# Graph-attention kernel on raw Bass: PSUM placement of the prologue weight products and the waits before each x prefetch

A Trainium2 kernel in raw Bass, reviewed for correctness before it was run.

## The reference

~~~python
import numpy as np
import jax
import jax.numpy as jnp
def _softmax(x, axis=-1):
    return jax.nn.softmax(x, axis=axis)
def _gelu(x):
    return jax.nn.gelu(x, approximate=True)
def _silu(x):
    return jax.nn.silu(x)
def _sigmoid(x):
    return jax.nn.sigmoid(x)
def _layernorm(x, axis=-1, eps=1e-05):
    m = jnp.mean(x, axis=axis, keepdims=True)
    v = jnp.var(x, axis=axis, keepdims=True)
    return (x - m) / jnp.sqrt(v + eps)
def _scatter_add(tgt, idx, src, axis=0):
    return tgt.at[idx].add(src)
def _segment_sum(src, seg, n):
    return jax.ops.segment_sum(src, seg, n)
kernel_name = 'mk_adj_seq_d1_adj_r2_ac45ef'
def setup_inputs(seed: int=0):
    np.random.seed(seed)
    _w = jnp.asarray
    def _rec_inputs():
        import jax
        import jax.numpy as jnp
        _gk = jax.random.key(seed)
        x = -0.0005207 + 1.001 * jax.random.normal(jax.random.fold_in(_gk, 1), (8, 2048, 128), jnp.float32)
        _w = (1.0 + jnp.arange(2048, dtype=jnp.float32)) ** (-0.5)
        _w = _w / _w.mean()
        _pij = jnp.clip(0.000976562 * _w[:, None] * _w[None, :], 0.0, 1.0)
        _a = jax.random.uniform(jax.random.fold_in(_gk, 2), (8, 2048, 2048)) < _pij
        _a = jnp.logical_or(_a, jnp.eye(2048, dtype=bool))
        _af = _a.astype(jnp.float32)
        _af = _af * jax.random.uniform(jax.random.fold_in(_gk, 3), (8, 2048, 2048), jnp.float32, 0.05, 1)
        adj = _af
        return (x, adj)
    x, adj = _rec_inputs()
    def _L0_gnn_setup():
        import jax, jax.numpy as jnp
        import numpy as np
        ALPHA = 0.2
        key = jax.random.key(seed)
        ks = jax.random.split(key, 6)
        B, N, F_IN, F_OUT = (4, 2048, 128, 128)
        return {'input': jax.random.normal(ks[0], (B, N, F_IN), dtype=jnp.float32), 'adj': jax.random.uniform(ks[1], (B, N, N), dtype=jnp.float32), 'W': jax.random.normal(ks[2], (F_IN, F_OUT), dtype=jnp.float32) * (np.sqrt(2.0) / np.sqrt(F_IN)), 'a1': jax.random.normal(ks[3], (F_OUT, 1), dtype=jnp.float32) * 0.1, 'a2': jax.random.normal(ks[4], (F_OUT, 1), dtype=jnp.float32) * 0.1, 'bias': jax.random.normal(ks[5], (N, F_OUT), dtype=jnp.float32) * 0.02}
    _L0_gnn_all = _L0_gnn_setup()
    _L0_gnn_in = {k: v for k, v in _L0_gnn_all.items() if k in ('W', 'a1', 'a2', 'bias')}
    del _L0_gnn_all
    return {'x': x, 'adj': adj, 'L0_gnn_W': _L0_gnn_in['W'], 'L0_gnn_a1': _L0_gnn_in['a1'], 'L0_gnn_a2': _L0_gnn_in['a2'], 'L0_gnn_bias': _L0_gnn_in['bias']}
def reference(x, adj, L0_gnn_W, L0_gnn_a1, L0_gnn_a2, L0_gnn_bias):
    import jax
    import jax.numpy as jnp
    def _L0_gnn_ref(input, adj, W, a1, a2, bias):
        import jax, jax.numpy as jnp
        import numpy as np
        ALPHA = 0.2
        h = jnp.einsum('bnf,fo->bno', input, W)
        f1 = h @ a1
        f2 = h @ a2
        e = f1 + jnp.swapaxes(f2, 1, 2)
        e = jnp.where(e >= 0, e, ALPHA * e)
        attention = jax.nn.softmax(adj * e, axis=1)
        h_prime = jnp.einsum('bij,bjo->bio', attention, h) + bias[None, :, :]
        return h_prime + input
    x = _L0_gnn_ref(x, adj, L0_gnn_W, L0_gnn_a1, L0_gnn_a2, L0_gnn_bias)
    return x
_drawn_inputs = setup_inputs
def setup_inputs(seed=0):
    import zlib
    import numpy as np
    out = dict(_drawn_inputs(seed))
    spreads = {}
    factors = {'L0_gnn_a1': 3.197, 'L0_gnn_a2': 2.793, 'L0_gnn_bias': 2.837}
    for name, (base, spread) in spreads.items():
        noise = np.random.default_rng([zlib.crc32(name.encode()), seed]).standard_normal(out[name].shape)
        drawn = base * np.exp(spread * noise) if base else spread * noise
        out[name] = jnp.asarray(drawn.astype(out[name].dtype))
    for name, factor in factors.items():
        out[name] = (out[name] * factor).astype(out[name].dtype)
    return out
~~~

## The kernel before

This version failed with a data race:

~~~text
PsumBankConflict: PSUM bank conflict (core 0): Activation READ(side_ps) and the earlier PE WRITE(side_ps) both use PSUM bank 7, partitions 0-31, and nothing orders them: the earlier instruction is PE instruction #3 and engine Activation is only synchronized with PE instructions through #2. Two engines may not access one 2048-byte PSUM bank within the same 32-partition quadrant at the same time, reads included and whether or not their bytes overlap (here partitions 0-127 on PE and 0-127 on Activation): the bank is one single-ported RAM per partition and the hardware does not arbitrate. On trn2 the NEFF runs to completion and NRT reports TRAINIUM_NC_ERROR_TYPE_PSUM_COLLISION (NRT_EXEC_COMPLETED_WITH_ERR, code 1004), a colliding read can return corrupted data and a colliding Activation or DVE write is mostly dropped; measured for every pairing of a PE write, an Activation read or write and a DVE read or write in one block, clean across quadrants and across banks. Order the two with a semaphore wait, or put them on different banks. (neuron-cc's scheduler fences such pairs, in a pass concourse does not run; Tile serializes the accesses to each PSUM bank.)
Prior Instruction I-2331 :  PE Matmult out=[dt.float32@side_ps_set+128:[[512, 128], [1, 128]]] in=[dt.float32@wT_set:[[128, 128], [1, 128]], dt.float32@a12_set+1:[[2, 128], [0, 128]]] start_tensor_calc=True stop_tensor_calc=True tile_size=(128, 128) tile_position=(0, 0)  update:S[wa_made]++1
[cut]
~~~

~~~python
from contextlib import ExitStack
import concourse.bass as bass
from concourse import mybir
ALU = mybir.AluOpType
ACT = mybir.ActivationFunctionType
AX_X = mybir.AxisListType.X
F32 = mybir.dt.float32
P = 128
CHUNK = 512
SLOPE = 0.2
NEG_BIG = -3.4028234663852886e38
AT_BANKS = 3
BLOCK_BUFS = 4
UNIT_COLS = 256
UNIT_BUFS = 4
def gat_kernel(
    nc: bass.Bass,
    x: bass.AP,
    adj: bass.AP,
    W: bass.AP,
    a1: bass.AP,
    a2: bass.AP,
    bias: bass.AP,
    out: bass.AP,
):
    B, N, F = x.shape
    O = W.shape[1]
    assert F == P and O == P and N % CHUNK == 0
    BLOCKS = N // P
    CHUNKS = N // CHUNK
    PER_CHUNK = CHUNK // P
    AT_PER_BATCH = BLOCKS * CHUNKS
    UNITS = N // UNIT_COLS
    PER_UNIT = UNIT_COLS // P
    assert UNITS % UNIT_BUFS == 0 and BLOCKS % BLOCK_BUFS == 0
    at_bank = [i % AT_BANKS for i in range(AT_PER_BATCH)]
    def chunk_before(i):
        j = i - 1
        while at_bank[j % AT_PER_BATCH] != at_bank[i]:
            j -= 1
        return j
    O_PIECES = [(1 + q // 2, q % 2, "O", q) for q in range(CHUNKS)]
    F_PIECES = [(11 + q // 2, q % 2, "F", q) for q in range(CHUNKS)]
    FIRST_ADD = BLOCKS - 1 - CHUNKS
    PER_BODY = len(O_PIECES) + len(F_PIECES)
    DOTS = [(kind, q) for q in range(CHUNKS) for kind in range(2)]
    assert len(DOTS) + 3 <= F_PIECES[0][0] and F_PIECES[-1][0] + 2 < BLOCKS
    def pieces(first, last):
        found = ([] if first else O_PIECES) + ([] if last else F_PIECES)
        return sorted(found)
    def side_base(b):
        if isinstance(b, int) and b == 0:
            return 0
        if isinstance(b, int) and b == B:
            return PER_BODY * (b - 1)
        return PER_BODY * b - len(O_PIECES)
    HALVES = [slice(0, BLOCKS // 2), slice(BLOCKS // 2, BLOCKS)]
    def dots_before(b):
        return BLOCKS + 2 * BLOCKS * b
    adj_units = adj.rearrange("b (t p) (u c) -> b u p t c", p=P, c=UNIT_COLS)
    x_rows = x.rearrange("b (t p) f -> b p t f", p=P)
    out_rows = out.rearrange("b (t p) f -> b p t f", p=P)
    bias_rows = bias.rearrange("(t p) f -> p t f", p=P)
    with ExitStack() as ctx:
        def sb(name, shape):
            return ctx.enter_context(nc.sbuf_tensor(name, shape, F32))
        def psum(name, shape):
            return ctx.enter_context(nc.psum_tensor(name, shape, F32))
        def sem(name):
            return ctx.enter_context(nc.semaphore(name))
        adj_sb = sb("adj_sb", [P, UNIT_BUFS, BLOCKS, UNIT_COLS])
        block = sb("block", [P, BLOCK_BUFS, N])
        f1_all = sb("f1_all", [P, 2, N])
        f_new = sb("f_new", [P, 2, BLOCKS])
        f2_all = sb("f2_all", [P, 2, BLOCKS])
        x_in = sb("x_in", [P, 2, BLOCKS, F])
        products = sb("products", [P, 2, BLOCKS, F])
        bias_sb = sb("bias_sb", [P, BLOCKS, F])
        yT_sb = sb("yT_sb", [P, N])
        out_sb = sb("out_sb", [P, BLOCKS, O])
        xn = sb("xn", [P, 2, F])
        chunk_max = sb("chunk_max", [P, 2, CHUNKS])
        neg_max = sb("neg_max", [P, 2, 1])
        z_sum = sb("z_sum", [P, 2, 1])
        z_inv = sb("z_inv", [P, 2, 1])
        ident = sb("ident", [P, P])
        w_sb = sb("w_sb", [P, O])
        wa_rows = sb("wa_rows", [P, 2, F])
        wT = sb("wT", [P, P])
        a12 = sb("a12", [P, 2])
        yT_ps = psum("yT_ps", [P, CHUNKS, CHUNK])
        at_ps = psum("at_ps", [P, AT_BANKS, CHUNK])
        side_ps = psum("side_ps", [P, CHUNK])
        weights_landed = sem("weights_landed")
        bias_landed = sem("bias_landed")
        x_landed = sem("x_landed")
        x_added = sem("x_added")
        multiplied = sem("multiplied")
        dots_done = sem("dots_done")
        first_f1 = sem("first_f1")
        f2_copied = sem("f2_copied")
        adj_landed = [sem(f"adj_landed{i}") for i in range(UNIT_BUFS)]
        zeroed = sem("zeroed")
        ident_ready = sem("ident_ready")
        wT_made = sem("wT_made")
        wT_copied = sem("wT_copied")
        wa_made = sem("wa_made")
        wa_ready = sem("wa_ready")
        adj_transposed = sem("adj_transposed")
        t_done = sem("t_done")
        e_done = sem("e_done")
        s_done = sem("s_done")
        max_done = sem("max_done")
        exp_done = sem("exp_done")
        inv_done = sem("inv_done")
        xn_done = sem("xn_done")
        mm_done = sem("mm_done")
        yT_copied = sem("yT_copied")
        first_made = sem("first_made")
        first_drained = [sem("first_drained_act"), sem("first_drained_dve")]
        side_made = sem("side_made")
        side_drained = sem("side_drained")
        out_stored = sem("out_stored")
        code = ctx.enter_context(nc.Block())
        def batches(eng, body):
            body(0, True, False)
            with eng.Fori(1, B - 1) as b:
                body(b, False, False)
            body(B - 1, False, True)
        def wait(eng, s, value):
            if not isinstance(value, int) or value > 0:
                eng.wait_ge(s, value)
        def parity(b):
            return b % 2
        def first_piece(q):
            return f1_all[:, 0, q * CHUNK:(q + 1) * CHUNK], yT_ps[:, q, :]
        def quarter(q):
            return slice(q * PER_CHUNK, (q + 1) * PER_CHUNK)
        @code.sync
        def _(sp):
            sp.dma_start(w_sb[:], W).then_inc(weights_landed, 16)
            sp.dma_start(a12[:, 0:1], a1).then_inc(weights_landed, 16)
            sp.dma_start(a12[:, 1:2], a2).then_inc(weights_landed, 16)
            for half in HALVES:
                sp.dma_start(x_in[:, 0, half], x_rows[0, :, half]).then_inc(x_landed, 16)
            def load_adj(b, m, wait_for):
                if wait_for is not None:
                    sp.wait_ge(adj_transposed, wait_for)
                sp.dma_start(adj_sb[:, m % UNIT_BUFS], adj_units[b, m]).then_inc(
                    adj_landed[m % UNIT_BUFS], 16)
            def load_x(b, first):
                halves = [(x_in[:, parity(b), half], x_rows[b, :, half]) for half in HALVES]
                if not first:
                    xn_count, added_count = BLOCKS * (b - 1), CHUNKS * (b - 1)
                    sp.wait_ge(xn_done, xn_count)
                    sp.wait_ge(x_added, added_count)
                for buffer, rows in halves:
                    sp.dma_start(buffer, rows).then_inc(x_landed, 16)
            def store_out(b):
                sp.wait_ge(side_drained, side_base(b + 1) + len(O_PIECES))
                sp.dma_start(out_rows[b], out_sb[:]).then_inc(out_stored, 16)
            per_unit = PER_UNIT * CHUNKS
            def load_batch(b, first, last):
                for m in range(UNITS):
                    count = b * UNITS + m - UNIT_BUFS + 1
                    if not first and m == 6:
                        store_out(b - 1)
                    load_adj(b, m, None if first and m < UNIT_BUFS else count * per_unit)
                    if first and m == 1:
                        for half in HALVES:
                            sp.dma_start(bias_sb[:, half], bias_rows[:, half]).then_inc(bias_landed, 16)
                    if not last and m == 2:
                        load_x(b + 1, first)
            batches(sp, load_batch)
            for q in range(CHUNKS):
                sp.wait_ge(side_drained, side_base(B) + q + 1)
                rows = slice(q * PER_CHUNK, (q + 1) * PER_CHUNK)
                sp.dma_start(out_rows[B - 1, :, rows], out_sb[:, rows]).then_inc(out_stored, 16)
            sp.wait_ge(out_stored, 16 * (B - 1 + CHUNKS))
        @code.gpsimd
        def _(pool):
            pool.memset(ident[:], 0.0).then_inc(zeroed, 1)
            pool.wait_ge(zeroed, 1)
            pool.affine_select(out=ident[:], in_=ident[:], compare_op=ALU.not_equal, fill=1.0, base=0,
                               pattern=[[-1, P]], channel_multiplier=1).then_inc(ident_ready, 1)
            def multiply(b, kind, q):
                if (kind, q) == DOTS[0]:
                    pool.wait_ge(x_landed, 32 * (b + 1))
                wa = wa_rows[:, kind:kind + 1, :].broadcast_to([P, PER_CHUNK, F])
                pool.tensor_tensor(products[:, kind, quarter(q), :], x_in[:, parity(b), quarter(q), :], wa,
                                   ALU.mult).then_inc(multiplied, 1)
            def copy_f2(b, dots):
                pool.wait_ge(dots_done, dots)
                pool.tensor_copy(f2_all[:, parity(b), :], f_new[:, 1, :]).then_inc(f2_copied, 1)
            def add_bias(b, q):
                pool.tensor_tensor(out_sb[:, quarter(q), :], x_in[:, parity(b), quarter(q), :],
                                   bias_sb[:, quarter(q), :], ALU.add).then_inc(x_added, 1)
            pool.wait_ge(wa_ready, 2)
            pool.wait_ge(x_landed, 32)
            for q in range(CHUNKS):
                multiply(0, 1, q)
            copy_f2(0, dots_before(0))
            pool.wait_ge(bias_landed, 32)
            def body(b, first, last):
                for n in range(BLOCKS):
                    k = BLOCKS * b + n
                    if n == FIRST_ADD:
                        wait(pool, out_stored, 16 * b)
                    pool.wait_ge(inv_done, k + 1)
                    wait(pool, mm_done, CHUNKS * (k - 1))
                    pool.tensor_tensor(xn[:, n % 2, :], x_in[:, parity(b), n, :],
                                       z_inv[:, n % 2, :].broadcast_to([P, F]), ALU.mult).then_inc(xn_done, 1)
                    if not last:
                        if 1 <= n <= len(DOTS):
                            multiply(b + 1, *DOTS[n - 1])
                        elif n == len(DOTS) + 2:
                            copy_f2(b + 1, dots_before(b + 1))
                    if FIRST_ADD <= n < FIRST_ADD + CHUNKS:
                        add_bias(b, n - FIRST_ADD)
            batches(pool, body)
        @code.scalar
        def _(act):
            def spread_f1(b, part, count):
                act.wait_ge(side_made, count)
                act.copy(f1_all[:, parity(b), part * CHUNK:(part + 1) * CHUNK], side_ps[:]
                         ).then_inc(side_drained, 1)
            def sum_dots(kind, q, count):
                act.wait_ge(multiplied, count)
                for r in range(q * PER_CHUNK, (q + 1) * PER_CHUNK):
                    product = products[:, kind, r, :]
                    act.activation(product, product, ACT.Identity, bias=0.0, scale=1.0,
                                   accum_out=f_new[:, kind, r:r + 1]).then_inc(dots_done, 1)
            def add_f(b, n, count):
                wait(act, mm_done, CHUNKS * (count - BLOCK_BUFS + 1))
                act.activation(block[:, n % BLOCK_BUFS, :], f1_all[:, parity(b), :], ACT.Identity,
                               bias=f2_all[:, parity(b), n:n + 1], scale=1.0).then_inc(t_done, 1)
            act.wait_ge(wT_made, 1)
            act.copy(wT[:], side_ps[:, 0:P]).then_inc(wT_copied, 1)
            for kind in range(2):
                act.wait_ge(wa_made, kind + 1)
                act.copy(wa_rows[:, kind, :], side_ps[:, kind * F:(kind + 1) * F]).then_inc(wa_ready, 1)
            for q in range(CHUNKS):
                sum_dots(1, q, q + 1)
            for q in range(0, CHUNKS, 2):
                act.wait_ge(first_made, q + 1)
                act.copy(*first_piece(q)).then_inc(first_drained[0], 1)
            for engine in range(2):
                act.wait_ge(first_drained[engine], CHUNKS // 2)
            act.wait_ge(f2_copied, 1)
            add_f(0, 0, 0)
            add_f(0, 1, 1)
            def body(b, first, last):
                todo = [(step, place, kind, part, i) for i, (step, place, kind, part)
                        in enumerate(pieces(first, last))]
                def side(step, place):
                    for s, p, kind, part, i in todo:
                        if (s, p) == (step, place) and kind == "F":
                            spread_f1(b + 1, part, side_base(b) + i + 1)
                for n in range(BLOCKS):
                    k = BLOCKS * b + n
                    side(n - 1, 1)
                    if n + 2 < BLOCKS:
                        add_f(b, n + 2, k + 2)
                    elif not last:
                        if n + 2 == BLOCKS:
                            act.wait_ge(side_drained, side_base(b) + len(todo))
                            act.wait_ge(f2_copied, b + 2)
                        add_f(b + 1, n + 2 - BLOCKS, k + 2)
                    act.wait_ge(max_done, k + 1)
                    wait(act, inv_done, k - 1)
                    E = block[:, n % BLOCK_BUFS, :]
                    act.activation(E, E, ACT.Exp, bias=neg_max[:, n % 2, :], scale=1.0,
                                   accum_out=z_sum[:, n % 2, :]).then_inc(exp_done, 1)
                    side(n, 0)
                    if not last and 2 <= n < 2 + len(DOTS):
                        sum_dots(*DOTS[n - 2], CHUNKS + len(DOTS) * b + n - 1)
                    if n == 0 and not first:
                        copy_yT(b - 1)
            def copy_yT(b):
                for c in range(CHUNKS // 2):
                    act.wait_ge(mm_done, CHUNKS * (BLOCKS * b + BLOCKS - 1) + c + 1)
                    act.copy(yT_sb[:, c * CHUNK:(c + 1) * CHUNK], yT_ps[:, c, :]).then_inc(yT_copied, 1)
            batches(act, body)
            copy_yT(B - 1)
        @code.vector
        def _(dve):
            def leaky(n, count):
                dve.wait_ge(t_done, count + 1)
                t = block[:, n % BLOCK_BUFS, :]
                dve.scalar_tensor_tensor(out=t, in0=t, scalar=SLOPE, in1=t, op0=ALU.mult,
                                         op1=ALU.max).then_inc(e_done, 1)
            def add_residual(b, part, count):
                dve.wait_ge(side_made, count)
                dve.wait_ge(x_added, CHUNKS * b + part + 1)
                rows = out_sb[:, quarter(part), :]
                dve.tensor_tensor(rows, side_ps[:].rearrange("p (r o) -> p r o", o=O), rows, ALU.add
                                  ).then_inc(side_drained, 1)
            def copy_yT(b):
                for c in range(CHUNKS // 2, CHUNKS):
                    dve.wait_ge(mm_done, CHUNKS * (BLOCKS * b + BLOCKS - 1) + c + 1)
                    dve.tensor_copy(yT_sb[:, c * CHUNK:(c + 1) * CHUNK], yT_ps[:, c, :]).then_inc(yT_copied, 1)
            def invert(n, count):
                dve.wait_ge(exp_done, count + 1)
                wait(dve, xn_done, count - 1)
                dve.reciprocal(z_inv[:, n % 2, :], z_sum[:, n % 2, :]).then_inc(inv_done, 1)
            counts = [dve.alloc_register(f"chunk_count{i}") for i in range(2)]
            dve.reg_mov(counts[0], AT_PER_BATCH + 1)
            dve.wait_ge(wa_ready, 1)
            dve.wait_ge(x_landed, 32)
            for r in range(BLOCKS):
                dve.tensor_tensor_reduce(products[:, 0, r, :], x_in[:, 0, r, :], wa_rows[:, 0, :], 1.0, 0.0,
                                         ALU.mult, ALU.add, f_new[:, 0, r:r + 1]).then_inc(first_f1, 1)
            for q in range(1, CHUNKS, 2):
                dve.wait_ge(first_made, q + 1)
                dve.tensor_copy(*first_piece(q)).then_inc(first_drained[1], 1)
            leaky(0, 0)
            def body(b, first, last):
                todo = [(step, place, kind, part, i) for i, (step, place, kind, part)
                        in enumerate(pieces(first, last))]
                def side(step, place):
                    for s, p, kind, part, i in todo:
                        if (s, p) == (step, place) and kind == "O":
                            add_residual(b - 1, part, side_base(b) + i + 1)
                static = first or last
                for n in range(BLOCKS):
                    k = BLOCKS * b + n
                    dve.wait_ge(e_done, k + 1)
                    for c in range(CHUNKS):
                        at = n * CHUNKS + c
                        if static:
                            dve.wait_ge(adj_transposed, CHUNKS * k + c + 1)
                        else:
                            dve.wait_ge(adj_transposed, counts[at % 2])
                            dve.reg_add(counts[(at + 1) % 2], counts[at % 2], 1)
                        chunk = block[:, n % BLOCK_BUFS, c * CHUNK:(c + 1) * CHUNK]
                        dve.tensor_tensor_reduce(chunk, at_ps[:, at_bank[at], :], chunk, 1.0, NEG_BIG,
                                                 ALU.mult, ALU.max, chunk_max[:, n % 2, c:c + 1]
                                                 ).then_inc(s_done, 1)
                        if c == 0 and not (first and n == 0):
                            invert((n - 1) % BLOCKS, k - 1)
                    side(n - 1, 1)
                    dve.wait_ge(s_done, CHUNKS * (k + 1))
                    wait(dve, exp_done, k - 1)
                    dve.tensor_reduce(neg_max[:, n % 2, :], chunk_max[:, n % 2, :], AX_X, ALU.max,
                                      negate=True).then_inc(max_done, 1)
                    if not (last and n == BLOCKS - 1):
                        leaky((n + 1) % BLOCKS, k + 1)
                    if n == 0 and not first:
                        copy_yT(b - 1)
                    side(n, 0)
            batches(dve, body)
            invert(BLOCKS - 1, B * BLOCKS - 1)
            copy_yT(B - 1)
            for q in range(CHUNKS):
                add_residual(B - 1, q, side_base(B) + q + 1)
        @code.tensor
        def _(pe):
            def transpose_chunk(b, n, c):
                m, half = n // PER_UNIT, n % PER_UNIT
                at = n * CHUNKS + c
                if c == 0 and half == 0:
                    pe.wait_ge(adj_landed[m % UNIT_BUFS], 16 * (UNITS // UNIT_BUFS * b + m // UNIT_BUFS + 1))
                wait(pe, s_done, AT_PER_BATCH * b + chunk_before(at) + 1)
                for r in range(PER_CHUNK):
                    last = pe.transpose(at_ps[:, at_bank[at], r * P:(r + 1) * P],
                                        adj_sb[:, m % UNIT_BUFS, c * PER_CHUNK + r, half * P:(half + 1) * P],
                                        ident[:])
                last.then_inc(adj_transposed, 1)
            def multiply_chunk(b, n, c):
                count = BLOCKS * b + n
                if c == 0:
                    pe.wait_ge(xn_done, count + 1)
                if n == 0:
                    wait(pe, yT_copied, CHUNKS * b)
                pe.matmul(yT_ps[:, c, :], xn[:, n % 2, :], block[:, n % BLOCK_BUFS, c * CHUNK:(c + 1) * CHUNK],
                          start=(n == 0), stop=(n == BLOCKS - 1)).then_inc(mm_done, 1)
            def spread(part, bank):
                for i in range(PER_CHUNK):
                    r = part * PER_CHUNK + i
                    last = pe.transpose(bank[:, i * P:(i + 1) * P], f_new[:, 0, r:r + 1].broadcast_to([P, P]),
                                        ident[:])
                return last
            def side_piece(b, kind, part, count):
                wait(pe, side_drained, count - 1)
                if kind == "F":
                    if part == 0:
                        pe.wait_ge(dots_done, dots_before(b))
                    spread(part, side_ps).then_inc(side_made, 1)
                else:
                    if part == 0:
                        pe.wait_ge(yT_copied, CHUNKS * (b + 1))
                    for i in range(PER_CHUNK):
                        r = part * PER_CHUNK + i
                        last = pe.matmul(side_ps[:, i * P:(i + 1) * P], yT_sb[:, r * P:(r + 1) * P], w_sb[:],
                                         start=True, stop=True)
                    last.then_inc(side_made, 1)
            pe.wait_ge(ident_ready, 1)
            pe.wait_ge(weights_landed, 48)
            pe.transpose(side_ps[:, 0:P], w_sb[:], ident[:]).then_inc(wT_made, 1)
            pe.wait_ge(wT_copied, 1)
            for kind in range(2):
                pe.matmul(side_ps[:, kind * F:(kind + 1) * F], a12[:, kind:kind + 1].broadcast_to([P, P]), wT[:],
                          start=True, stop=True).then_inc(wa_made, 1)
            for q in range(CHUNKS):
                pe.wait_ge(first_f1, PER_CHUNK * (q + 1))
                spread(q, yT_ps[:, q, :]).then_inc(first_made, 1)
            for c in range(AT_BANKS):
                transpose_chunk(0, 0, c)
            for engine in range(2):
                pe.wait_ge(first_drained[engine], CHUNKS // 2)
            pe.wait_ge(wa_ready, 2)
            def body(b, first, last):
                todo = [(step, place, kind, part, i) for i, (step, place, kind, part)
                        in enumerate(pieces(first, last))]
                def side(step, place):
                    for s, p, kind, part, i in todo:
                        if (s, p) == (step, place):
                            side_piece(b - 1 if kind == "O" else b + 1, kind, part, side_base(b) + i + 1)
                for n in range(BLOCKS):
                    transpose_chunk(b, n, CHUNKS - 1)
                    for c in range(CHUNKS):
                        if n > 0:
                            multiply_chunk(b, n - 1, c)
                        elif not first:
                            multiply_chunk(b - 1, BLOCKS - 1, c)
                        if c < CHUNKS - 1:
                            if n + 1 < BLOCKS:
                                transpose_chunk(b, n + 1, c)
                            elif not last:
                                transpose_chunk(b + 1, 0, c)
                        if c == 1:
                            side(n, 0)
                    side(n, 1)
            batches(pe, body)
            for c in range(CHUNKS):
                multiply_chunk(B - 1, BLOCKS - 1, c)
            for q in range(CHUNKS):
                side_piece(B - 1, "O", q, side_base(B) + q + 1)
_INS = ["x", "adj", "L0_gnn_W", "L0_gnn_a1", "L0_gnn_a2", "L0_gnn_bias"]
def kernel(**inputs):
    import numpy as _np
    import concourse.bacc as _bacc
    from concourse import mybir as _mybir
    from concourse.bass_utils import run_bass_kernel_spmd as _run
    nc = _bacc.Bacc("TRN2", target_bir_lowering=False, num_devices=1)
    arrays, args = {}, []
    for name in _INS:
        a = _np.ascontiguousarray(inputs[name])
        arrays[f"in_{name}_dram"] = a
        args.append(nc.dram_tensor(f"in_{name}_dram", a.shape, _mybir.dt.from_np(a.dtype), kind="ExternalInput").ap())
    args.append(nc.dram_tensor("out_0_dram", tuple(inputs["x"].shape), F32, kind="ExternalOutput").ap())
    gat_kernel(nc, *args)
    r = _run(nc, [arrays], core_ids=[0])
    return r.results[0]["out_0_dram"]
~~~

## The change

The kernel computes one graph-attention layer over eight batches. It transposes adjacency blocks on the PE, builds and normalises the scores on the Vector, Scalar and GpSimd engines, and accumulates the weighted x in PSUM before the final product with W. This edit puts the two prologue products W·a1 and W·a2 in separate banks of `at_ps`, so that the Activation copy of one does not share a bank with the PE write of the other. PE waits for both copies before the first adjacency transposes reuse those banks. The x prefetch now waits until every earlier waiter on `x_landed` has passed and drops a wait that `xn_done` already implies.

~~~diff
--- before.py
+++ after.py
@@ -148,15 +148,15 @@
                     sp.wait_ge(adj_transposed, wait_for)
                 sp.dma_start(adj_sb[:, m % UNIT_BUFS], adj_units[b, m]).then_inc(
                     adj_landed[m % UNIT_BUFS], 16)
             def load_x(b, first):
-                halves = [(x_in[:, parity(b), half], x_rows[b, :, half]) for half in HALVES]
-                if not first:
-                    xn_count, added_count = BLOCKS * (b - 1), CHUNKS * (b - 1)
-                    sp.wait_ge(xn_done, xn_count)
-                    sp.wait_ge(x_added, added_count)
-                for buffer, rows in halves:
-                    sp.dma_start(buffer, rows).then_inc(x_landed, 16)
+                if first:
+                    sp.wait_ge(first_f1, 1)
+                    sp.wait_ge(multiplied, 1)
+                else:
+                    sp.wait_ge(xn_done, BLOCKS * (b - 1))
+                for half in HALVES:
+                    sp.dma_start(x_in[:, parity(b), half], x_rows[b, :, half]).then_inc(x_landed, 16)
             def store_out(b):
                 sp.wait_ge(side_drained, side_base(b + 1) + len(O_PIECES))
                 sp.dma_start(out_rows[b], out_sb[:]).then_inc(out_stored, 16)
             per_unit = PER_UNIT * CHUNKS
@@ -237,9 +237,9 @@
             act.wait_ge(wT_made, 1)
             act.copy(wT[:], side_ps[:, 0:P]).then_inc(wT_copied, 1)
             for kind in range(2):
                 act.wait_ge(wa_made, kind + 1)
-                act.copy(wa_rows[:, kind, :], side_ps[:, kind * F:(kind + 1) * F]).then_inc(wa_ready, 1)
+                act.copy(wa_rows[:, kind, :], at_ps[:, kind, 0:F]).then_inc(wa_ready, 1)
             for q in range(CHUNKS):
                 sum_dots(1, q, q + 1)
             for q in range(0, CHUNKS, 2):
                 act.wait_ge(first_made, q + 1)
@@ -398,18 +398,18 @@
             pe.wait_ge(weights_landed, 48)
             pe.transpose(side_ps[:, 0:P], w_sb[:], ident[:]).then_inc(wT_made, 1)
             pe.wait_ge(wT_copied, 1)
             for kind in range(2):
-                pe.matmul(side_ps[:, kind * F:(kind + 1) * F], a12[:, kind:kind + 1].broadcast_to([P, P]), wT[:],
+                pe.matmul(at_ps[:, kind, 0:F], a12[:, kind:kind + 1].broadcast_to([P, P]), wT[:],
                           start=True, stop=True).then_inc(wa_made, 1)
             for q in range(CHUNKS):
                 pe.wait_ge(first_f1, PER_CHUNK * (q + 1))
                 spread(q, yT_ps[:, q, :]).then_inc(first_made, 1)
+            pe.wait_ge(wa_ready, 2)
             for c in range(AT_BANKS):
                 transpose_chunk(0, 0, c)
             for engine in range(2):
                 pe.wait_ge(first_drained[engine], CHUNKS // 2)
-            pe.wait_ge(wa_ready, 2)
             def body(b, first, last):
                 todo = [(step, place, kind, part, i) for i, (step, place, kind, part)
                         in enumerate(pieces(first, last))]
                 def side(step, place):
~~~

## The check

The check is the build for the chip, then a run in the instruction-level simulator with its race detector on. The run must end, and the outputs must be finite and agree with the reference within bounds. The ways it can end:

A. it passes
B. a data race: two accesses to the same memory (SBUF, PSUM or DRAM) that nothing orders, a PSUM bank conflict among them
C. a semaphore race: a wait that different increments can meet, or an increment or clear that is not ordered with a wait and can change what the wait sees
D. deadlock or hang: instructions wait on each other for ever, whether the build finds the cycle, the simulator stops, or the run times out
E. NaN or inf turns up in an output or on the way
F. wrong values: finite, but they differ from the reference by more than the check allows
G. a read of memory that was never written or still holds another tile's data, or an access out of bounds
H. the build refuses the kernel: no space, an operand or instruction that the hardware rules do not allow, or a check of the builder such as low-precision accumulation
I. the chip stops the program with an error

## The review, before the run

Sizes: B=8, 16 blocks, 4 chunks. `yT_ps` holds PSUM banks 0–3, `at_ps` 4–6 and `side_ps` 7.

**Reported conflict.** The products now go to `at_ps[:, kind, 0:F]`, banks 4 and 5. Activation reads bank 4 after `wa_made` 1 while PE may write bank 5, and afterwards PE writes only banks 0–3. `pe.wait_ge(wa_ready, 2)` now precedes the first `transpose_chunk`, so banks 4 and 5 are free by then. The `side_ps` read for `wT` is closed by `pe.wait_ge(wT_copied, 1)`. The first F piece, which waits for `side_drained` 0, is therefore safe. The moved wait closes no cycle, because the Activation copies need only `wa_made`.

**`x_landed`.** DVE and Pool both wait for 32. Batch 1's DMAs are issued only after `first_f1` 1 and `multiplied` 1, so both waits have passed. For a later batch b, `xn_done` ≥ 16(b-1) follows Pool's wait for 32·b at n=1 of body b-2. No wait can be met by a mixture of increments.

**`x_in` reuse without `x_added`.** This place deserves the least trust. The old batch's `add_bias` runs at n=11..14, after which Pool issues xn for n=15, and that instruction makes the 16th increment. Waiting for it covers the earlier Pool reads, provided Pool completion is in order. Each Q7 core takes its instructions in order, and the race message also counts "through #" an instruction. DVE's prologue reads are covered through `inv_done`.

**`at_ps` rotation.** `at_bank[63]` is 0. `chunk_before` gives -1, -3, -1 for at=0, 1, 2 (at=2 reaches index 62, so -2), and i-3 from there on. The waits are thus `s_done` ≥ 64b, 64b-2 and 64b-1, each naming the last reader of that bank.

**`side_ps`.** Piece i waits for `side_drained` i-1, which totally orders the DVE and Activation increments. Bases are 0, 4, 12, …, 52, then 56, and the final count is 60. These agree in PE, DVE, Activation and SP.

**`yT_ps` / `yT_sb`.** PE waits for both `first_drained` semaphores, then `yT_copied` 4b. Two engines increment `yT_copied`, but every wait asks for a full batch. `yT_sb` is rewritten only after `mm_done` values that follow the O matmuls in PE order.

**Small buffers.**
- `block`: `mm_done` ≥ 4(count-3).
- `xn`: `mm_done` ≥ 4(k-1).
- `z_sum`: `inv_done` ≥ k-1.
- `z_inv`: `xn_done` ≥ count-1.
- `neg_max`: `exp_done` ≥ k-1.
- Same-engine reads on DVE wait on `e_done` and `s_done`.

**Dots.** 16 in the prologue plus 32 per body matches `dots_before`. Activation's rewrite of `f_new` follows `first_made`/`first_drained` in batch 0, then `side_made` and `f2_copied`. Pool's rewrite of `products` follows its `dots_done` wait.

**DMA semaphores.** Each `adj_landed` reload waits until the buffer's previous unit is fully transposed. `out_stored` is 16 per batch, then four quarters: 16·(7+4)=176. Pool waits 16b before refilling `out_sb`.

**Register counts.** `counts[0]` starts at 65 for batch 1, chunk 0; 64 alternations per batch return to register 0.

**Deadlock.** PE step 2 needs O1 drained. DVE does that after block 2's chunks, whose last transpose opened the step. F pieces at steps 11–12 drain similarly on Activation. SP's `load_x` stalls `load_adj(b, 3)`, but xn 15 needs only unit 0 of body b, already loaded. In body 0 it needs only prologue work.

**Numerics and space.** Softmax runs along the free axis i with the maximum subtracted, and `(att @ x) @ W` equals the reference. All work is fp32. SBUF use is about 172 KiB per partition. Every byte read was written first.

The earlier run stopped in the prologue, so the steady state had not been exercised. That is the main remaining doubt.

A 81%, B 6%, C 4%, D 3%, E 1%, F 3%, G 1%, H 1%, I 0%.

Forecast: A.

## The result

The version passed the check.

## Why

The tool message decides the main point. In the earlier version Activation read `side_ps` while PE was writing `out=[dt.float32@side_ps_set+128:...` from `a12_set+1`. That operand and offset identify the `kind` 1 matmul, which met the copy of `kind` 0 in bank 7. The wait `act.wait_ge(wa_made, kind + 1)` was right for the bytes, but for `kind` 0 it ordered only the first of two matmuls into one bank.

**Separate banks.** `yT_ps` takes four banks, `at_ps` three and `side_ps` one, so `at_ps[:, kind, 0:F]` is bank 4 for `kind` 0 and bank 5 for `kind` 1. While Activation copies bank 4, PE may write bank 5; while it copies bank 5, PE may write banks 0–3 in `spread`. Each copy waits for the only prologue matmul into its bank.

**Reuse of banks 4 and 5.** The next writers are `transpose_chunk(0, 0, c)` for c = 0, 1, 2. Their `s_done` targets are 0, -2 and -1, so `wait` emits nothing for them. The moved line `pe.wait_ge(wa_ready, 2)` orders them after the copies.

Left at its old place, it would have come too late. `first_f1` covers the `kind` 0 copy, because DVE first waits for `wa_ready` 1. Nothing on PE's path would have covered the `kind` 1 copy, so chunk 1 could write bank 5 during that read (not run).

**`side_ps` after the move.** Activation's only prologue read there is the `wT` copy, and `pe.wait_ge(wT_copied, 1)` precedes everything later on PE. The first F piece waits for a `side_drained` count of 0, which is no wait, but that line already orders it.

**`x_landed`.** DVE and Pool both wait for 32, and each half of a load adds 16. Batch 1's loads now follow `sp.wait_ge(first_f1, 1)` and `sp.wait_ge(multiplied, 1)`, each of which is raised after its engine passed that wait. For b ≥ 2, `xn_done` ≥ 16(b-1) comes after Pool's wait for 32b at n = 1 of body b-2.

Without the two first-batch waits, batch 1's increments could help to meet a wait meant for batch 0. The earlier version had no such wait, but its run stopped at the bank conflict, so that fault was not shown.

**`x_in` without `x_added`.** `FIRST_ADD` is 16 - 1 - 4 = 11, so the bias adds run at n = 11 to 14. The 16th `xn_done` of the batch comes from n = 15, later on the same engine. Had `FIRST_ADD` been 12, the last add would follow that increment and the next load could overwrite its input (not run).

**No new cycle.** SP at m = 2 of batch b waits for the last `xn` of batch b-1. The `invert` behind it needs one transposed chunk of batch b, from unit 0, already requested at m = 0. In batch 0 the two waits need only prologue work.

The earlier run shows the conflict that the separate banks remove. The evidence does not settle whether the other parts of the edit were needed, since the run took them together. No run with one part left out is shown.

## On a chip

The pass leaves open whether `x_in` may be reloaded on the strength of Pool's last `xn` increment; the Trainium skill's "GPSIMD Engine Reference" supports it, since each core takes instructions in order and completion needs all eight cores. The accuracy of `Exp` is also open: the Trainium skill's "ScalarE: Activation LUTs" gives its table a budget of 400 ULP, and no chip run is shown.

## The review in hindsight

The forecast was right. The deciding step was to count PSUM banks and then look for the next writers of banks 4 and 5: "`pe.wait_ge(wa_ready, 2)` now precedes the first `transpose_chunk`". Naming `wT_copied` as a guard of the remaining prologue read of `side_ps` closed the other side of the move. Working out that the 16th `xn` follows the bias adds closed the dropped wait.

There are two real flaws, neither of which changes the result. The list "-1, -3, -1 for at=0, 1, 2 (at=2 reaches index 62, so -2)" contradicts itself; the third value is -2, and the waits given after it are correct.

The line "Pool's rewrite of `products` follows its `dots_done` wait" is incomplete. In the prologue DVE writes `products[:, 0, r, :]`, and the 16 `dots_done` increments there belong to `kind` 1. What puts Pool's first rewrite of `kind` 0 after DVE is `pool.wait_ge(inv_done, k + 1)`, ahead of `multiply` in the body.

## What to carry to other kernels

When two engines share a PSUM bank, order every access of one to that bank in a 32-partition quadrant against every access of the other, reads included, and not only the write of the bytes being read; otherwise use separate banks. When scratch data moves into a buffer with its own rotation, check that buffer's first writes, because their waits may be for zero or less, and put the wait for the scratch reader before them. When a wait is dropped as implied by another, find the increment that implies it and confirm that it comes after the last access on that engine and that completion there is in order, which it is not for DMAs.
